# A change to a kernel

A Trainium2 kernel in raw Bass. Each change is traced through the code before it is run; then its result is given, and at the end why.

## The inputs

The reference program's inputs, by name, type and shape:

~~~text
x: float32 [64, 32, 256]
itok_B_0_7: int32 [64]
fside_8xS_0: float32 [8, 32]
itok_B_0_15: int32 [64]
L0_cond_weights: float32 [8, 32, 32]
L0_ffn_U: float32 [8, 256, 64]
L0_ffn_V: float32 [8, 64, 256]
L0_ffn_W1: float32 [256, 256]
L0_ffn_b1: float32 [256]
L0_ffn_W2: float32 [256, 8]
L0_ffn_b2: float32 [8]
L1_cond_W: float32 [16, 256, 256]
L1_cond_b: float32 [16, 256]
L1_ffn_gate_w: float32 [64, 256]
L1_ffn_w_gate: float32 [64, 176, 256]
L1_ffn_w_up: float32 [64, 176, 256]
L1_ffn_w_down: float32 [64, 256, 176]
L1_ffn_sh_gate: float32 [352, 256]
L1_ffn_sh_up: float32 [352, 256]
L1_ffn_sh_down: float32 [256, 352]
~~~

## The kernel

This version passes the check below. Parts that the changes do not touch are left out, as marked.

~~~python
from contextlib import ExitStack
import concourse.bass as bass
from concourse import mybir
F32 = mybir.dt.float32
BF16 = mybir.dt.bfloat16
I32 = mybir.dt.int32
U32 = mybir.dt.uint32
ALU = mybir.AluOpType
ACT = mybir.ActivationFunctionType
AX = mybir.AxisListType
P = 128
B, S, D = 64, 32, 256
N = B * S
NS0, NS1 = 8, 16
K0, R0 = 8, 64
E, TOPK, F, FS = 64, 6, 176, 352
CAP = 2 * ((N * TOPK + E - 1) // E)
DC = D // P
G = 4
GT = N // G
TG = GT // P
TT = N // P
BG = B // G
BT = P // S
KR = K0 * R0
KC = KR // P
TJ = CAP // P
H = P // 2
SPACED = CAP + H
SLOTS = E * SPACED
RW = 272
TOK, WGT, EID = D, D + 1, D + 1 + TOPK
QP = 32
K3 = 3 * QP
SR = 8
UN = 8
FR, FT = P, F - P
CU = 64
WROW = DC * (FR + CU + FT + FR) + D
SCH = [(0, P), (P, P), (2 * P, FS - 2 * P)]
UE = 4
NW = 16
UL = 8
E1 = E + UL
FIXED = 8
RUN = 7
KEY = 256
FREE = E - FIXED
STEP = FREE // RUN
def most_and_widths(e):
    if e < FIXED:
        return CAP, [144, 184, 248, 312, CAP]
    rank = (e - FIXED) % RUN * STEP + (e - FIXED) // RUN
    most = min(CAP, N * TOPK // (rank + 1))
    p = (FREE - rank - 0.5) / FREE
    mean = N * TOPK / E
    usual = mean + mean / 3 * (p ** 0.135 - (1 - p) ** 0.135) / 0.1975
    return most, sorted({min(most, max(H, round((usual + more) / 8) * 8)) for more in (-8, 8, 32)} | {most})
USED, UNUSED, LANDED, EXPERT = range(4)
READ = 4
assert TJ * P == CAP and G * GT == N and STEP == 8
def program(nc, x, xT, idq0, idb0, idb1, w0, fs0, W1, b1, W2, b2, VT, UT, cW, cb, gT, wblk, wdt, sgu, sd, out):
    ctx = ExitStack()
    with ctx:
        def sb(name, shape, dt=F32):
            return ctx.enter_context(nc.sbuf_tensor(name, shape, dt))
        def sem(name):
            return ctx.enter_context(nc.semaphore(name))
        slots_d = nc.dram_tensor("slot_rows", [E1 * SPACED, RW], F32).ap()
        by_expert = slots_d.rearrange("(e s) d -> e s d", s=SPACED)
        acc = [nc.dram_tensor(f"acc{j}", [N, D], F32).ap() for j in range(2)]
        ident = sb("ident", [P, P])
        identb = sb("identb", [P, P], BF16)
        tri = sb("tri", [P, P], BF16)
        onesb = sb("onesb", [P, P], BF16)
        sel = sb("sel", [3 * K0, KR], BF16)
        iota64 = sb("iota64", [P, E])
        e_off = sb("e_off", [P, E1])
        pcol = sb("pcol", [P, 1])
        iota_i = sb("iota_i", [P, E], I32)
        e_off_i = sb("e_off_i", [P, E1], I32)
        pcol_i = sb("pcol_i", [P, 1], I32)
        tokid = sb("tokid", [P, TT], I32)
        zrow = sb("zrow", [P, D])
        blank = sb("blank", [H, RW])
        i_q0 = sb("i_q0", [P, TT], I32)
        f_q0 = sb("f_q0", [P, TT])
        i_b0 = sb("i_b0", [K3, B], I32)
        i_b1 = sb("i_b1", [K3, B], I32)
        f_b0 = sb("f_b0", [K3, B])
        f_b1 = sb("f_b1", [K3, B])
        pm = sb("pm", [K3, 1])
        pa = sb("pa", [K3, 1])
        pb = sb("pb", [K3, 1])
        maskq = sb("maskq", [P, NS0, TT], U32)
        bd = sb("bd", [P, TT, P])
        fs_s = sb("fs_s", [NS0, S])
        fs3 = sb("fs3", [K3, S], BF16)
        fsr = sb("fsr", [NS0, S])
        bias0 = sb("bias0", [K3, B, S], BF16)
        cTs = sb("cTs", [P, G, DC, GT])
        W1s = sb("W1s", [P, DC, D])
        b1s = sb("b1s", [P, DC])
        W2s = sb("W2s", [P, DC, K0])
        b2s = sb("b2s", [P, K0])
        VTs = sb("VTs", [P, DC, KR])
        UTs = sb("UTs", [P, KC, D])
        cbs = sb("cbs", [NS1, D])
        cbr = sb("cbr", [NS1, D])
        cb3 = sb("cb3", [K3, D], BF16)
        ohb = sb("ohb", [K3, B, S], BF16)
        cw = sb("cw", [P, BG, DC, D])
        gTs = sb("gTs", [P, DC, E])
        sgus = sb("sgus", [P, DC, 2, FS])
        sds = sb("sds", [P, len(SCH), D])
        base = sb("base", [P, TT, D])
        x_g = sb("x_g", [P, TG, D])
        xT_g = sb("xT_g", [P, DC, GT])
        h0T = sb("h0T", [P, DC, GT])
        hT = sb("hT", [P, DC, GT])
        lg = sb("lg", [P, TG, K0])
        lgm = sb("lgm", [P, TG])
        alp = sb("alp", [P, TG, K0])
        alr = sb("alr", [P, TG, K0])
        als = sb("als", [P, TG, K0, 3], BF16)
        alT = sb("alT", [3 * K0, GT], BF16)
        spread = sb("spread", [P, 2, GT])
        z = sb("z", [P, KC, GT])
        x1T = sb("x1T", [P, DC, GT])
# ... lines 130 to 138 left out
        OH = sb("OH", [P, TOPK, TG * E])
        M = sb("M", [P, TG * E], BF16)
        mc = sb("mc", [P, TG + 1, E], BF16)
        sa = sb("sa", [P, TG * E])
        sc = sb("sc", [P, TG * E])
        slf = sb("slf", [P, TOPK, TG])
        sli = sb("sli", [P, 2, TOPK, TG], I32)
        sil = sb("sil", [P, len(SCH), GT])
        hs = sb("hs", [P, len(SCH), GT])
# ... lines 148 to 160 left out
        wcol = sb("wcol", [P, SR, TJ])
        wk = sb("wk", [P, TJ, TOPK])
        cw_flat = cw[:, :, :, :].rearrange("p s k n -> p (s k n)")
        xg = cw_flat[:, 0:UE * TJ * RW].rearrange("p (u j d) -> p u j d", j=TJ, d=RW)
# ... lines 165 to 168 left out
        ones_and_sums = xgT2[:, :, :, :].rearrange("p a k n -> p (a k n)").bitcast(BF16)
        OHb = ones_and_sums[:, 0:TOPK * TG * E].rearrange("p (k n) -> p k n", n=TG * E)
        OHt = ones_and_sums[:, TOPK * TG * E:(TOPK + 3) * TG * E].rearrange("p (k n) -> p k n", n=TG * E)
        hh = sb("hh", [P, 2, 2, CAP])
        yo = [t[:, b * TJ * D:(b + 1) * TJ * D].rearrange("p (j d) -> p j d", d=D)
# ... lines 174 to 176 left out
        flat = [t[:, :, :].rearrange("p k n -> p (k n)") for t in (h0T, hT, VTs, UTs, x1T, spread, bd, z)]
        wb = [wb2[:, 0, :], wb2[:, 1, :]] + [t[:, 0:WROW] for t in flat] + [t[:, t.shape[1] // 2:t.shape[1] // 2 + WROW] for t in flat[-2:]]
        past_rows = cw_flat[:, UE * TJ * RW:]
        wb += [past_rows[:, i * WROW:(i + 1) * WROW] for i in range(4)]
        wt_later = [W1s[:, 0, :], W1s[:, 1, :]] + [t[:, :, :].rearrange("p t e -> p (t e)") for t in (Ls, Lm)] + [sa[:, :], sc[:, :], wt_more[:, 0, :], wt_more[:, 1, :]]
        wt_later += [past_rows[:, 4 * WROW + i * D:4 * WROW + (i + 1) * D] for i in range(3)] + [wt_more[:, 2, :]]
        wt = [wt4[:, i, :] for i in range(UE)] + wt_later
        bank = [ctx.enter_context(nc.psum_tensor(f"bank{i}", [P, 512], F32)) for i in range(8)]
        bankb = bank[1][:, :].bitcast(BF16)
        COND = [6, 7, 2, 3]
        GUB = [0, 2, 4]
        SDB = [(7, 6), (7, 0)]
        def gcol(b, k, lo, n):
            o = k * (FR + CU + FT + FR) + lo
            return wb[b][:, o:o + n]
        def g_first(b, k): return gcol(b, k, 0, FR)
        def rest(b, k): return gcol(b, k, FR, CU + FT)
        def u_first(b, k): return gcol(b, k, FR + CU + FT, FR)
        def down_first(b): return wb[b][:, WROW - D:WROW]
        s_tick = sem("tick")
        s_const = sem("consts_made")
        s_dve0 = sem("dve_setup")
        s_q = sem("mixing_ids_loaded")
        s_ids = sem("bias_ids_loaded")
        s_wall = sem("mix_weights_loaded")
        s_fs = sem("mix_bias_loaded")
        s_w1 = sem("first_layer_weights_loaded")
        s_w = sem("second_layer_weights_loaded")
        s_w2 = sem("later_weights_loaded")
        s_ws = sem("shared_weights_loaded")
        s_unused = [sem(f"unused_slots_filled{i}") for i in range(UN)]
        s_x = sem("x_loaded")
        s_xT = sem("xT_loaded")
        s_mix = sem("mixed_in_psum")
        s_h0a = sem("h0_ready_scalar")
        s_h0v = sem("h0_ready_vector")
        s_hp = sem("hidden_in_psum")
        s_h = sem("hidden_ready")
        s_vx = sem("vx_in_psum")
        s_lp = sem("mixture_logits_in_psum")
        s_e = sem("mixture_exp_in")
        s_eo = sem("mixture_exp_out")
        s_al = sem("alpha_split")
        s_aTp = sem("alphaT_in_psum")
        s_aT = sem("alphaT_ready")
        s_sp = sem("spread_in_psum")
        s_spr = sem("spread_ready")
        s_z = sem("z_ready")
        s_up = sem("u_in_psum")
        s_x1 = sem("x1_ready")
        s_x1p = sem("x1_rows_in_psum")
        s_base = sem("base_ready")
        s_cw = [sem(f"cond_weights_loaded{t}") for t in range(TG)]
        s_bias0 = sem("bias0_ready")
        s_hz = sem("hidden_zeroed")
        s_cb3 = sem("bias1_parts_made")
        s_cp = sem("cond_rows_in_psum")
        s_cta = sem("cond_rows_ready_scalar")
        s_ctv = sem("cond_rows_ready_vector")
        s_cTp = sem("condT_in_psum")
        s_cTa = sem("condT_ready_scalar")
        s_cTv = sem("condT_ready_vector")
        s_cv = sem("sums_chain")
        s_rp = sem("router_logits_in_psum")
        s_m8 = sem("router_shifted")
        s_m8e = sem("router_exp_out")
        s_M = sem("choice_mask_ready")
        s_rk = sem("rank_in_psum")
        s_rkr = sem("rank_read")
        s_pair = sem("slots_ready")
        s_scat = [sem(f"rows_dispatched{g}") for g in range(G)]
        s_v = sem("vector_chain")
        s_sh = sem("shared_in_psum")
        s_sil = sem("shared_silu_ready")
        s_hs = sem("shared_hidden_ready")
        s_sdp = sem("shared_down_in_psum")
        s_sb = sem("shared_added")
        s_flags = sem("flags_ready")
        s_land = sem("rows_landed")
        s_fl = sem("flags_chain")
        s_wb = [sem(f"expert_weights_loaded{i}") for i in range(NW)]
        s_ids2 = sem("slot_ids_copied")
        s_wk = sem("slot_weights_masked")
        s_xg = [sem(f"expert_rows_loaded{i}") for i in range(UE)]
        s_xp = sem("tokensT_in_psum")
        s_xs = sem("tokensT_ready_scalar")
        s_xv = sem("tokensT_ready_vector")
        s_gu = sem("gate_up_in_psum")
        s_sg = sem("silu_ready")
        s_hh = sem("expert_hidden_ready")
        s_dp = sem("down_in_psum")
        s_ys = sem("rows_ready_scalar")
        s_yv = sem("rows_ready_vector")
        s_acc = [sem(f"rows_added{j}") for j in range(2)]
        s_yin = [[sem(f"sums{j}_loaded{q}") for q in range(G * (j + 1))] for j in range(2)]
        s_wz = sem("short_weights_padded")
        s_wz2 = sem("later_short_weights_padded")
        s_fin = sem("output_ready")
        s_out = sem("output_stored")
        def by_pieces(eng, used, work, done):
            with eng.If(used > P):
                work(0, P)
                with eng.If(used > P + H):
                    work(1, P)
                    with eng.If(used > 2 * P):
                        with eng.If(used > 2 * P + H):
                            work(2, P)
                        with eng.Else():
                            work(2, H)
                    with eng.Else():
                        eng.sem_inc(done or s_tick, 16)
                with eng.Else():
                    work(1, H)
                    eng.sem_inc(done or s_tick, 16)
            with eng.Else():
                with eng.If(used > H):
                    work(0, P)
                with eng.Else():
                    work(0, H)
                eng.sem_inc(done or s_tick, 32)
        def notes(eng):
            known = {}
            def get(what, e, u):
                lead = u % READ
                if (what, u - lead) not in known:
                    for old in [k for k in known if k[0] == what and k[1] < u - 3 * READ]:
                        del known[old]
                    known[what, u - lead] = nc.values_load_multi_w_load_instructions(
                        facts[0:1, what, bass.ds(e - lead, READ)], engines=[eng.engine],
                        skip_runtime_bounds_check_because="a count of rows clamped to 1 to CAP, a row number clamped to the table by the minimum with CAP, or the number of an expert")[1]
                return known[what, u - lead][lead]
            return get
        def all_steps(step):
            for e in range(E):
                step(e, e, first=e == 0)
        def in_rounds(eng, step):
            with eng.Fori(0, E // UL) as i:
                for u in range(UL):
                    step(i * UL + u, u)
        def weights(eng, e, b):
            eng.dma_start(wb[b], wblk[bass.ds(e, 1), :, :].rearrange("a p n -> p (a n)")).then_inc(s_wb[b], 16)
            eng.dma_start(wt[b][0:FT], wdt[bass.ds(e, 1), :, :].rearrange("a p n -> p (a n)")).then_inc(s_wb[b], 16)
        block = ctx.enter_context(nc.Block())
        LAND0 = 6
        @block.sync
        def _(sp):
            sp.sem_inc(s_xp, 2 * UE)
            sp.sem_inc(s_ids2, 2 * UE)
            sp.dma_start(i_q0[:, :], idq0).then_inc(s_q, 16)
            for q in range(BT):
                sp.dma_start(wall[q * S:(q + 1) * S], w0.rearrange("n c d -> c n d")).then_inc(s_wall, 16)
            sp.dma_start(x_g[:, :, :], x[0:GT, :].rearrange("(t p) d -> p t d", p=P)).then_inc(s_x, 16)
            sp.dma_start(fs_s[:, :], fs0).then_inc(s_fs, 16)
            sp.dma_start(i_b0[:, :], idb0.to_broadcast([K3, B])).then_inc(s_ids, 16)
            sp.dma_start(i_b1[:, :], idb1.to_broadcast([K3, B])).then_inc(s_ids, 16)
            sp.dma_start(W1s[:, :, :], W1.rearrange("(k p) n -> p k n", p=P)).then_inc(s_w1, 16)
            sp.dma_start(b1s[:, :], b1).then_inc(s_w1, 16)
            sp.dma_start(VTs[:, :, :], VT.rearrange("(k p) n -> p k n", p=P)).then_inc(s_w, 16)
            sp.dma_start(W2s[:, :, :], W2.rearrange("(k p) n -> p k n", p=P)).then_inc(s_w, 16)
            sp.dma_start(b2s[:, :], b2.rearrange("(a n) -> a n", a=1).to_broadcast([P, K0])).then_inc(s_w, 16)
            sp.dma_start(UTs[:, :, :], UT.rearrange("(k p) n -> p k n", p=P)).then_inc(s_w2, 16)
            sp.dma_start(xT_g[:, :, :], xT[:, 0:GT].rearrange("(k p) n -> p k n", p=P)).then_inc(s_xT, 16)
            sp.dma_start(cbs[:, :], cb).then_inc(s_w2, 16)
            sp.dma_start(gTs[:, :, :], gT.rearrange("(k p) n -> p k n", p=P)).then_inc(s_w2, 16)
            def cond_weights(g, t):
                for q in range(BT):
                    m = t * BT + q
                    which = sp.value_load(i_b1[0:1, g * BG + m:g * BG + m + 1], min_val=0, max_val=NS1 - 1)
                    sp.dma_start(cw[:, m, :, :], cW[bass.ds(which, 1), :, :].rearrange("a (k p) n -> p (a k) n", p=P)).then_inc(s_cw[t], 16)
            sp.wait_ge(s_ids, 32)
            for t in range(TG):
                cond_weights(0, t)
            sp.dma_start(sgus[:, :, :, :], sgu.rearrange("(k p) a n -> p k a n", p=P)).then_inc(s_ws, 16)
            for c, (lo, n) in enumerate(SCH):
                sp.dma_start(sds[0:n, c, :], sd[lo:lo + n, :]).then_inc(s_ws, 16)
            for g in range(G - 1):
                sp.wait_ge(s_mix, 2 * g + 2)
                sp.dma_start(x_g[:, :, :], x[(g + 1) * GT:(g + 2) * GT, :].rearrange("(t p) d -> p t d", p=P)).then_inc(s_x, 16)
                sp.wait_ge(s_x1, 2 * g + 2)
                sp.dma_start(xT_g[:, :, :], xT[:, (g + 1) * GT:(g + 2) * GT].rearrange("(k p) n -> p k n", p=P)).then_inc(s_xT, 16)
                for t in range(TG):
                    sp.wait_ge(s_cp, TG * g + t + 1)
                    cond_weights(g + 1, t)
            sp.wait_ge(s_wz, 1)
            weights(sp, 0, 0)
            weights(sp, 1, 1)
            sp.wait_ge(s_up, DC * G)
            weights(sp, 2, 2)
            weights(sp, 3, 3)
            sp.wait_ge(s_const, 3)
            sp.wait_ge(s_wz2, 1)
            sp.wait_ge(s_mix, DC * G)
            sp.wait_ge(s_cp, TG * G)
            sp.wait_ge(s_x1p, 2 * G)
            for e in range(UE, FIXED):
                weights(sp, e, e)
            sp.wait_ge(s_flags, 3)
            get, first = notes(sp), notes(sp)
            def fill(e, u):
                sp.dma_start(slots_d[bass.ds(get(UNUSED, e, u), H), :], blank[:, :]).then_inc(s_unused[u % UN], 16)
            for e in range(UL):
                fill(e, e)
            sp.wait_ge(s_wz2, 2)
            for e in range(FIXED, NW):
                weights(sp, first(EXPERT, e, e), e)
            for g in range(G):
                sp.wait_ge(s_scat[g], 16 * TOPK * TG)
            def loads(e, u):
                def load(j, rows):
                    sp.dma_start(xg[0:rows, u % UE, j, :], by_expert[bass.ds(expert, 1), j * P:j * P + rows, :].rearrange("a p d -> p (a d)")).then_inc(s_xg[u % UE], 16)
                used, expert = get(USED, e, u), get(EXPERT, e, u)
                sp.wait_ge(s_unused[u % UN], (16 // UN) * (e - u % UN + UN))
                sp.sem_inc(s_tick, 1)
                by_pieces(sp, used, load, s_xg[u % UE])
            def step(e, u):
                sp.wait_ge(s_xp, 2 * e + 2)
                sp.wait_ge(s_ids2, 2 * e + 2)
                sp.sem_inc(s_tick, 1)
                loads(e, u)
                fill(e + UL, u + UL)
            in_rounds(sp, step)
            for j in range(2):
                sp.wait_ge(s_land, LAND0 + E + 1 + j)
                n = TG // (j + 1)
                for q in range(TT // n):
                    sp.dma_start(yin[j][:, q * n:(q + 1) * n, :], acc[j][q * n * P:(q + 1) * n * P, :].rearrange("(t p) d -> p t d", p=P))\
                      .then_inc(s_yin[j][q], 16)
            for q in range(2 * G):
                sp.wait_ge(s_fin, q + 1)
                sp.dma_start(out[q * GT // 2:(q + 1) * GT // 2, :].rearrange("(t p) d -> p t d", p=P), base[:, q * TG // 2:(q + 1) * TG // 2, :]).then_inc(s_out, 16)
            sp.wait_ge(s_out, 16 * 2 * G)
        @block.gpsimd
        def _(pool):
            pool.sem_inc(s_land, LAND0)
            pool.memset(ident[:, :], 0.0)
            pool.memset(tri[:, :], 1.0)
            pool.memset(sel[:, :], 1.0)
            pool.memset(onesb[:, :], 1.0)
            pool.memset(blank[:, :], 0.0)
            pool.iota(e_off_i[:, :], [[SPACED, E1]], base=0, channel_multiplier=0)
            pool.iota(iota_i[:, :], [[1, E]], base=0, channel_multiplier=0)
            pool.memset(onesf[:, :], 1.0)
            pool.iota(pcol_i[:, :], [[0, 1]], base=0, channel_multiplier=1)
            pool.iota(tokid[:, :], [[P, TT]], base=0, channel_multiplier=1).then_inc(s_const, 1)
            pool.wait_ge(s_const, 1)
            pool.affine_select(out=ident[:, :], in_=ident[:, :], compare_op=ALU.not_equal, fill=1.0, base=0,
                               pattern=[[-1, P]], channel_multiplier=1)
            pool.affine_select(out=tri[:, :], in_=tri[:, :], compare_op=ALU.is_gt, fill=0.0, base=0,
                               pattern=[[1, P]], channel_multiplier=-1).then_inc(s_const, 1)
            selv = sel[:, :].rearrange("p (k r) -> p k r", r=R0)
            pool.affine_select(out=selv, in_=selv, compare_op=ALU.is_ge, fill=0.0, base=0,
                               pattern=[[-3, K0], [0, R0]], channel_multiplier=1)
            pool.iota(blank[:, TOK:TOK + 1].bitcast(I32), [[0, 1]], base=N, channel_multiplier=1).then_inc(s_const, 1)
            pool.wait_ge(s_const, 3)
            pool.affine_select(out=selv, in_=selv, compare_op=ALU.is_ge, fill=0.0, base=2,
                               pattern=[[3, K0], [0, R0]], channel_multiplier=-1)
            pool.tensor_copy(identb[:, :], ident[:, :]).then_inc(s_const, 1)
            pool.wait_ge(s_bias0, 1)
            pool.memset(zrow[:, :], 0.0).then_inc(s_const, 1)
            pool.memset(wt4[:, :, :], 0.0).then_inc(s_wz, 1)
            pool.memset(hh[:, :, :, :], 0.0).then_inc(s_hz, 1)
            pool.wait_ge(s_x1, 2)
            pool.wait_ge(s_const, 5)
            for j in range(2):
                pool.dma_start(acc[j].rearrange("(p r) d -> p r d", p=P),
                               zrow[:, :].unsqueeze(1).to_broadcast([P, N // P, D])).then_inc(s_acc[j], 16)
            for g in range(G):
                pool.wait_ge(s_pair, 2 * (g + 1))
                for t in range(TG):
                    for k in range(TOPK):
                        pool.indirect_dma_start(slots_d, bass.IndirectOffsetOnAxis(sli[:, g % 2, k, t:t + 1], 0),
                                                ctok[:, g % 2, t, :], None, bounds_check=SLOTS - 1, oob_is_err=False)\
                            .then_inc(s_scat[g], 16)
            pool.wait_ge(s_flags, 4)
            get = notes(pool)
            def scatters(e, u):
                def scatter(j, rows):
                    if j == 1:
                        pool.wait_ge(s_ys, 2 * e + 3)
                        pool.sem_inc(s_tick, 1)
                    if j == 2:
                        pool.wait_ge(s_yv, e + 2)
                        pool.sem_inc(s_tick, 1)
                    pool.indirect_dma_start(acc[u % 2], bass.IndirectOffsetOnAxis(sids[0:rows, u % SR, j:j + 1], 0),
                                            yo[u % UE][0:rows, j, :], None, bounds_check=N - 1, oob_is_err=False, compute_op=ALU.add).then_inc(s_acc[u % 2], 16)
                used, landed = get(USED, e, u), pool.value_load(facts[0:1, LANDED, bass.ds(e, 1)], min_val=16, max_val=16 * (TJ * E + TJ))
                pool.wait_ge(s_acc[u % 2], landed)
                pool.sem_inc(s_land, 1)
                pool.wait_ge(s_ys, 2 * e + 2)
                pool.sem_inc(s_tick, 1)
                by_pieces(pool, used, scatter, None)
            def step(e, u):
                scatters(e, u)
            in_rounds(pool, step)
            landed = [pool.value_load(last_wait[0:1, j:j + 1], min_val=1, max_val=16 * (TJ * E + TJ)) for j in range(2)]
            for j in range(2):
                pool.wait_ge(s_acc[j], landed[j])
                pool.sem_inc(s_land, 1)
        @block.scalar
        def _(act):
            act.sem_inc(s_ys, 1)
            def mixed(g):
                act.wait_ge(s_mix, 2 * g + 1)
                act.activation(h0T[:, 0, :], bank[0][:, :], ACT.Copy).then_inc(s_h0a, 1)
            def base_rows(g):
                for h in range(2):
                    act.wait_ge(s_x1p, 2 * g + h + 1)
                    act.activation(base[:, g * TG + 2 * h:g * TG + 2 * h + 2, :],
                                   bank[4 + h][:, :].rearrange("p (t d) -> p t d", d=D), ACT.Copy).then_inc(s_base, 1)
            def hidden(g):
                for c in range(DC):
                    act.wait_ge(s_hp, 2 * g + 1 + c)
                    act.activation(hT[:, c, :], bank[2 + c][:, :], ACT.Relu, bias=b1s[:, c:c + 1]).then_inc(s_h, 1)
            def group(g):
                act.wait_ge(s_e, g + 1)
                act.activation(alp[:, :, :], lg[:, :, :], ACT.Exp).then_inc(s_eo, 1)
                act.wait_ge(s_aTp, g + 1)
                act.activation(alT[:, :], bankb[0:3 * K0, 0:GT], ACT.Copy).then_inc(s_aT, 1)
                for c in range(KC):
                    act.wait_ge(s_sp, KC * g + c + 1)
                    if c >= 2:
                        act.wait_ge(s_z, KC * g + c - 1)
                    act.activation(spread[:, c % 2, :], bank[2 + c % 2][:, :], ACT.Copy).then_inc(s_spr, 1)
                if g >= 2:
                    act.wait_ge(s_scat[g - 2], 16 * TOPK * TG)
                for t in (0, 2):
                    act.wait_ge(s_cp, TG * g + t + 1)
                    act.activation(ctok[:, g % 2, t, 0:D], bank[COND[t]][:, 0:D], ACT.Copy).then_inc(s_cta, 1)
                act.wait_ge(s_cTp, 2 * g + 1)
                act.activation(cTs[:, g, :, 0:2 * P], bank[0][:, :].rearrange("p (k n) -> p k n", n=2 * P), ACT.Copy).then_inc(s_cTa, 1)
                if g < G - 1:
                    mixed(g + 1)
                act.wait_ge(s_m8, g + 1)
                act.activation(Lm[:, :, :], Lm[:, :, :], ACT.Exp).then_inc(s_m8e, 1)
                act.activation(v8m[:, :, :], v8m[:, :, :], ACT.Exp).then_inc(s_m8e, 1)
                if g < G - 1:
                    base_rows(g)
                    hidden(g + 1)
            def tokens(e, u):
                act.wait_ge(s_xp, 2 * (e + UE) + 1)
                act.activation(xgT[u % UE][:, 0, :], bank[0][:, 0:CAP], ACT.Copy).then_inc(s_xs, 1)
            mixed(0)
            hidden(0)
            for g in range(G):
                group(g)
            for g in range(G):
                for c, (lo, n) in enumerate(SCH):
                    if g == G - 1 and c == 2:
                        tokens(0, 0)
                    act.wait_ge(s_sh, len(SCH) * g + c + 1)
                    if g:
                        act.wait_ge(s_hs, len(SCH) * (g - 1) + c + 1)
                    act.activation(sil[0:n, c, :], bank[GUB[c]][0:n, :], ACT.Silu).then_inc(s_sil, 1)
                    if g == 0 and c == 1:
                        base_rows(G - 1)
            def step(e, u, first=False):
                if not first:
                    act.wait_ge(s_hh, 2 * e)
                act.wait_ge(s_gu, 3 * e + 1)
                act.activation(sg[:, 0, :], bank[2][:, 0:CAP], ACT.Silu).then_inc(s_sg, 1)
                act.wait_ge(s_gu, 3 * e + 2)
                act.activation(sg[0:FT, 1, :], bank[4][0:FT, 0:CAP], ACT.Silu).then_inc(s_sg, 1)
                if not first:
                    rows_out(e - 1, u - 1)
                if not (isinstance(e, int) and e >= E - 2):
                    tokens(e + 2, u + 2)
                if not first and e - 1 < E - NW:
                    weights(act, get(EXPERT, e - 1 + NW, u - 1 + NW), (u - 1) % NW)
            def rows_out(e, u):
                act.wait_ge(s_ids2, 2 * (e + UE) + 2)
                act.wait_ge(s_land, LAND0 + e - 1)
                for j in range(2):
                    act.wait_ge(s_dp, 2 * e + 1 + j)
                    act.activation(yo[u % UE][:, j, :], bank[5 + j][:, 0:D], ACT.Copy, scale=wcol[:, u % SR, j:j + 1]).then_inc(s_ys, 1)
            act.wait_ge(s_flags, 3)
            get = notes(act)
            tokens(1, 1)
            all_steps(step)
            rows_out(E - 1, E - 1)
        @block.vector
        def _(dve):
            v = nc.vector
            links = [0]
            def link(ins):
                links[0] += 1
                ins.then_inc(s_v, 1)
                dve.wait_ge(s_v, links[0])
            def mixed(g):
                dve.wait_ge(s_mix, 2 * g + 2)
                v.tensor_copy(h0T[:, 1, :], bank[1][:, :]).then_inc(s_h0v, 1)
            dve.sem_inc(s_yv, 1)
            v.memset(gath0[:, :, :], 0.0)
            v.memset(bd[:, 0:TG, :], 0.0)
            v.memset(mc[:, :, :], 0.0)
            v.memset(unused[:, :], 0.0)
            v.memset(ctok[:, :, :, EID + TOPK:RW], 0.0)
            v.memset(fs3[:, :], 0.0)
            v.memset(cb3[:, :], 0.0)
# ... lines 575 to 582 left out
            def mixing(lo, hi):
                for n in range(NS0):
                    link(v.copy_predicated(gath0[:, lo:hi, :], maskq[:, n, lo:hi].unsqueeze(2).to_broadcast([P, hi - lo, S]),
                                           wall[:, n, :].unsqueeze(1).to_broadcast([P, hi - lo, S])))
                for q in range(BT):
                    last = v.tensor_copy(bd[q * S:(q + 1) * S, lo:hi, q * S:(q + 1) * S], gath0[q * S:(q + 1) * S, lo:hi, :])
                last.then_inc(s_dve0, 1)
            def biases(lo, hi):
                v.tensor_tensor(bias0[:, lo:hi, :], f_b0[:, lo:hi].unsqueeze(2).to_broadcast([K3, hi - lo, S]),
                                fs3[:, :].unsqueeze(1).to_broadcast([K3, hi - lo, S]), ALU.mult).then_inc(s_bias0, 1)
# ... lines 593 to 614 left out
            def cond_bias():
                dve.wait_ge(s_w2, 48)
                link(v.tensor_copy(cb3[0:NS1, :], cbs[:, :]))
                link(v.tensor_tensor(cbr[:, :], cbs[:, :], cb3[0:NS1, :], ALU.subtract))
                link(v.tensor_copy(cb3[QP:QP + NS1, :], cbr[:, :]))
                link(v.tensor_copy(cbs[:, :], cb3[QP:QP + NS1, :]))
                link(v.tensor_tensor(cbr[:, :], cbr[:, :], cbs[:, :], ALU.subtract))
                v.tensor_copy(cb3[2 * QP:2 * QP + NS1, :], cbr[:, :]).then_inc(s_cb3, 1)
            def shared_hidden(g, c):
                n = SCH[c][1]
                dve.wait_ge(s_sil, len(SCH) * g + c + 1)
                v.tensor_tensor(hs[0:n, c, :], sil[0:n, c, :], bank[GUB[c] + 1][0:n, :], ALU.mult).then_inc(s_hs, 1)
            def shared_add(g, halves=range(2)):
                for h in halves:
                    dve.wait_ge(s_sdp, 2 * g + h + 1)
                    rows2 = base[:, g * TG + 2 * h:g * TG + 2 * h + 2, :]
                    v.tensor_tensor(rows2, rows2, bank[SDB[g == G - 1][h]][:, :].rearrange("p (t d) -> p t d", d=D), ALU.add).then_inc(s_sb, 1)
            def slots_begun():
                link(v.tensor_tensor(sc[:, :], sc[:, :], sa[:, :], ALU.add))
                link(v.tensor_tensor(OH[:, :, :], OHb[:, :, :], sc[:, :].unsqueeze(1).to_broadcast([P, TOPK, TG * E]), ALU.mult))
            def slots_summed(g):
                link(v.reduce_sum(slf[:, :, :], OH[:, :, :].rearrange("p k (t e) -> p k t e", e=E), AX.X))
                v.tensor_copy(sli[:, g % 2, :, :], slf[:, :, :]).then_inc(s_pair, 1)
            def choice_weights(g):
                dve.wait_ge(s_m8e, 2 * g + 2)
                link(v.reduce_sum(zs[:, :], Lm[:, :, :], AX.X))
                link(v.reciprocal(zs[:, :], zs[:, :]))
                link(v.tensor_tensor(v8m[:, :, :], v8m[:, :, :], zs[:, :].unsqueeze(2).to_broadcast([P, TG, 8]), ALU.mult))
                link(v.reduce_sum(s6[:, :], v8m[:, :, 0:TOPK], AX.X))
                link(v.tensor_scalar(s6[:, :], s6[:, :], 1e-20, None, ALU.add))
                link(v.reciprocal(s6[:, :], s6[:, :]))
                v.tensor_copy(ctok[:, g % 2, :, EID:EID + TOPK], i8f[:, :, 0:TOPK])
                v.tensor_tensor(ctok[:, g % 2, :, WGT:WGT + TOPK], v8m[:, :, 0:TOPK],
                                s6[:, :].unsqueeze(2).to_broadcast([P, TG, TOPK]), ALU.mult).then_inc(s_pair, 1)
            def group(g):
                last_group = g == G - 1
                dve.wait_ge(s_lp, g + 1)
                link(v.tensor_tensor(lg[:, :, :], bank[0][:, 0:TG * K0].rearrange("p (t k) -> p t k", k=K0),
                                     b2s[:, :].unsqueeze(1).to_broadcast([P, TG, K0]), ALU.add))
                link(v.reduce_max(lgm[:, :], lg[:, :, :], AX.X))
                v.tensor_tensor(lg[:, :, :], lg[:, :, :], lgm[:, :].unsqueeze(2).to_broadcast([P, TG, K0]),
                                ALU.subtract).then_inc(s_e, 1)
                dve.wait_ge(s_eo, g + 1)
                link(v.reduce_sum(lgm[:, :], alp[:, :, :], AX.X))
                link(v.reciprocal(lgm[:, :], lgm[:, :]))
                link(v.tensor_tensor(alp[:, :, :], alp[:, :, :], lgm[:, :].unsqueeze(2).to_broadcast([P, TG, K0]), ALU.mult))
                link(v.tensor_copy(als[:, :, :, 0], alp[:, :, :]))
                link(v.tensor_tensor(alr[:, :, :], alp[:, :, :], als[:, :, :, 0], ALU.subtract))
                link(v.tensor_copy(als[:, :, :, 1], alr[:, :, :]))
                link(v.tensor_tensor(alr[:, :, :], alr[:, :, :], als[:, :, :, 1], ALU.subtract))
                v.tensor_copy(als[:, :, :, 2], alr[:, :, :]).then_inc(s_al, 1)
                if g:
                    slots_begun()
                else:
                    cond_bias()
                for c in range(KC):
                    if g and c == 2:
                        slots_summed(g - 1)
                    elif c == 2:
                        v.tensor_scalar(ohb[:, :, :], f_b1[:, :].unsqueeze(2).to_broadcast([K3, B, S]), pm[:, 0:1], None, ALU.is_equal).then_inc(s_cb3, 1)
                    dve.wait_ge(s_vx, KC * g + c + 1)
                    dve.wait_ge(s_spr, KC * g + c + 1)
                    v.tensor_tensor(z[:, c, :], spread[:, c % 2, :], bank[4 + c][:, :], ALU.mult).then_inc(s_z, 1)
                if g == 0:
                    biases(BG, B)
                dve.wait_ge(s_xT, 16 * g + 16)
                for c in range(DC):
                    dve.wait_ge(s_up, DC * g + c + 1)
                    v.tensor_tensor(x1T[:, c, :], xT_g[:, c, :], bank[c][:, :], ALU.add).then_inc(s_x1, 1)
                if g >= 2:
                    dve.wait_ge(s_scat[g - 2], 16 * TOPK * TG)
                for t in (1, 3):
                    dve.wait_ge(s_cp, TG * g + t + 1)
                    v.tensor_copy(ctok[:, g % 2, t, 0:D], bank[COND[t]][:, 0:D]).then_inc(s_ctv, 1)
                v.tensor_copy(ctok[:, g % 2, :, TOK].bitcast(I32), tokid[:, g * TG:(g + 1) * TG])
                dve.wait_ge(s_cTp, 2 * g + 2)
                v.tensor_copy(cTs[:, g, :, 2 * P:4 * P], bank[1][:, :].rearrange("p (k n) -> p k n", n=2 * P)).then_inc(s_cTv, 1)
                dve.wait_ge(s_rp, g + 1)
                link(v.tensor_copy(Ls[:, :, :].rearrange("p t e -> p (t e)"), bank[6][:, 0:TG * E]))
                for t in range(TG):
                    last = v.max(v8[:, t, :], Ls[:, t, :])
                link(last)
                v.tensor_tensor(Lm[:, :, :], Ls[:, :, :], v8[:, :, 0:1].to_broadcast([P, TG, E]), ALU.subtract)
                v.tensor_tensor(v8m[:, :, :], v8[:, :, :], v8[:, :, 0:1].to_broadcast([P, TG, 8]), ALU.subtract).then_inc(s_m8, 1)
                if not last_group:
                    mixed(g + 1)
                for t in range(TG):
                    last = v.max_index(i8[:, t, :], v8[:, t, :], Ls[:, t, :])
                link(last)
                v.tensor_copy(mc[:, 0, :], mc[:, TG, :])
                link(v.tensor_copy(i8f[:, :, :], i8[:, :, :]))
                for k in range(TOPK):
                    last = v.tensor_tensor(OHb[:, k, :].rearrange("p (t e) -> p t e", e=E),
                                           iota64[:, :].unsqueeze(1).to_broadcast([P, TG, E]),
                                           i8f[:, :, k:k + 1].to_broadcast([P, TG, E]), ALU.is_equal)
                link(last)
                with nc.allow_low_precision(reason="counts up to 16 are exact"):
                    link(v.tensor_tensor(OHt[:, :, :], OHb[:, 0:3, :], OHb[:, 3:6, :], ALU.add))
                    link(v.tensor_tensor(M[:, :], OHt[:, 0, :], OHt[:, 1, :], ALU.add))
                    link(v.tensor_tensor(M[:, :], M[:, :], OHt[:, 2, :], ALU.add))
                    for t in range(TG):
                        last = v.tensor_tensor(mc[:, t + 1, :], mc[:, t, :], M[:, t * E:(t + 1) * E], ALU.add)
                        if t < TG - 1:
                            link(last)
                last.then_inc(s_M, 1)
                if last_group:
                    shared_hidden(0, 0)
                else:
                    choice_weights(g)
                dve.wait_ge(s_rk, g + 1)
                v.tensor_scalar(sa[:, :], bank[6][:, TG * E:2 * TG * E], float(CAP), float(SLOTS), ALU.is_ge, ALU.mult)
                v.tensor_tensor(sc[:, :].rearrange("p (t e) -> p t e", e=E), bank[6][:, TG * E:2 * TG * E].rearrange("p (t e) -> p t e", e=E),
                                e_off[:, 0:E].unsqueeze(1).to_broadcast([P, TG, E]), ALU.add).then_inc(s_rkr, 1)
                if last_group:
                    last = v.tensor_scalar(unused[:, 0:E], bank[6][:, 0:E], float(CAP), None, ALU.min)
                    last.then_inc(s_fl, 1)
                dve.wait_ge(s_rkr, g + 1)
                if last_group:
                    slots_begun()
                    slots_summed(g)
                    shared_hidden(0, 1)
                    shared_hidden(0, 2)
                    choice_weights(g)
            for g in range(G):
                group(g)
            steps = [1]
            def flink(ins):
                steps[0] += 1
                ins.then_inc(s_fl, 1)
                dve.wait_ge(s_fl, steps[0])
            part = [OH[:, :, :].rearrange("p k n -> p (k n)")[:, i * E:(i + 1) * E] for i in range(5)]
            key, top, place, ids, count = part
            def keys_sorted():
                flink(v.tensor_scalar(ids, iota64[:, :], -1.0, float(E), ALU.mult, ALU.add))
                flink(v.scalar_tensor_tensor(key, unused[:, 0:E], float(KEY), ids, ALU.mult, ALU.add))
                flink(v.tensor_copy(place[:, 0:FIXED], key[:, 0:FIXED]))
                flink(v.memset(key[:, 0:FIXED], 0.0))
                for r in range(FREE // 8):
                    flink(v.max(top[:, 8 * r:8 * r + 8], key))
                    if r < FREE // 8 - 1:
                        flink(v.scalar_tensor_tensor(key, key, top[:, 8 * r + 7:8 * r + 8], key, ALU.is_lt, ALU.mult))
# ... lines 756 to 776 left out
            def padded(which):
                for t in which:
                    last = v.memset(t, 0.0)
                last.then_inc(s_wz2, 1)
# ... lines 781 to 788 left out
            def tokens(e, u):
                dve.wait_ge(s_xp, 2 * (e + UE) + 2)
                v.tensor_copy(xgT[u % UE][:, 1, :], bank[1][:, 0:CAP]).then_inc(s_xv, 1)
# ... lines 792 to 802 left out
            def slots(e, u):
# ... lines 804 to 807 left out
                if u:
                    dve.wait_ge(s_ids2, 2 * (e + UE) + 1)
                    dve.sem_inc(s_tick, 1)
                v.scalar_tensor_tensor(wk[:, :, :], xg[:, u % UE, :, EID:EID + TOPK], iota64[:, bass.ds(e, 1)],
                                       xg[:, u % UE, :, WGT:WGT + TOPK], ALU.is_equal, ALU.mult).then_inc(s_wk, 1)
                dve.wait_ge(s_wk, e + 1)
                dve.sem_inc(s_tick, 1)
                v.reduce_sum(wcol[:, u % SR, :], wk[:, :, :], AX.X).then_inc(s_ids2, 1)
            def rows_out(e, u):
                dve.wait_ge(s_ids2, 2 * (e + UE) + 2)
                dve.wait_ge(s_land, LAND0 + e - 1)
                dve.wait_ge(s_dp, 2 * e + 2)
                v.tensor_scalar(yo[u % UE][:, 2, :], bank[7][:, 0:D], wcol[:, u % SR, 2:3], None, ALU.mult).then_inc(s_yv, 1)
# ... lines 821 to 855 left out
            def vx_part(o, c):
                return mm(bank[4 + o][:, :], VTs[:, c, o * P:(o + 1) * P], h0T[:, c, :], start=c == 0, stop=c == DC - 1)
            def vx(o):
                vx_part(o, 0)
                vx_part(o, 1).then_inc(s_vx, 1)
            def mix(g):
                pe.wait_ge(s_x, 16 * g + 16)
                for c in range(DC):
                    for t in range(TG):
                        mm(bank[c][:, t * P:(t + 1) * P], x_g[:, t, c * P:(c + 1) * P], bd[:, g * TG + t, :], start=t == 0, stop=False)
                    if g == 0:
                        pe.wait_ge(s_bias0, 1)
                    mm(bank[c][:, :], onesb[0:K3, :], bias0[:, g * BG:(g + 1) * BG, :].rearrange("p b s -> p (b s)"),
                       start=False, stop=True).then_inc(s_mix, 1)
            def base_rows(g):
                for h in range(2):
                    for c in range(DC):
                        for t in (2 * h, 2 * h + 1):
                            last = tr(bank[4 + h][:, (t % 2) * D + c * P:(t % 2) * D + (c + 1) * P], x1T[:, c, t * P:(t + 1) * P], ident[:, :])
                    last.then_inc(s_x1p, 1)
# ... lines 876 to 907 left out
                def spread_alpha(c):
                    if c >= 2:
                        pe.wait_ge(s_spr, KC * g + c - 1)
                    mm(bank[2 + c % 2][:, :], sel[:, c * P:(c + 1) * P], alT[:, :], start=True, stop=True).then_inc(s_sp, 1)
# ... lines 912 to 940 left out
                def condT(t):
                    pe.wait_ge(s_ctv if t % 2 else s_cta, 2 * g + t // 2 + 1)
                    for c in range(DC):
                        last = tr(bank[t // 2][:, c * 2 * P + (t % 2) * P:c * 2 * P + (t % 2 + 1) * P], ctok[:, g % 2, t, c * P:(c + 1) * P], ident[:, :])
                    if t % 2:
                        last.then_inc(s_cTp, 1)
                def router(t):
                    pe.wait_ge(s_cTv if t >= 2 else s_cTa, g + 1)
                    for c in range(DC):
                        last = mm(bank[6][:, t * E:(t + 1) * E], cTs[:, g, c, t * P:(t + 1) * P], gTs[:, c, :], start=c == 0, stop=c == DC - 1)
                    if t == TG - 1:
                        last.then_inc(s_rp, 1)
# ... lines 953 to 1021 left out
                def turn(c, j):
                    return tr(bank[c][:, j * P:(j + 1) * P], xg[:, u % UE, j, c * P:(c + 1) * P], ident[:, :])
# ... lines 1024 to 1048 left out
                def gate_up(n):
                    for o, w, m in ((2, g_first, FR), (4, rest, CU + FT), (3, u_first, FR)):
                        if first and o == 4:
                            pe.wait_ge(s_hs, len(SCH) * G)
                        if not first and o != 2:
                            pe.wait_ge(s_hh, 2 * e - 1 if o == 4 else 2 * e)
                        for c in range(DC):
                            ins = mm(bank[o][0:m, 0:n], w(b, c), xgT[u % UE][:, c, 0:n], start=c == 0, stop=c == DC - 1)
                        ins.then_inc(s_gu, 1)
                def by_widths(each):
                    if len(each) == 1:
                        gate_up(each[0])
                        return
                    mid = len(each) // 2
                    with pe.If(used > each[mid - 1]):
                        by_widths(each[mid:])
                    with pe.Else():
                        by_widths(each[:mid])
# ... lines 1067 to 1074 left out
                def tile(j):
                    o = bank[5 + j][:, 0:D]
                    mm(o, hh[:, u % 2, 0, j * P:(j + 1) * P], down_first(u % NW), start=True, stop=False)
                    return mm(o, hh[:, u % 2, 1, j * P:(j + 1) * P], wt[u % NW], start=False, stop=True)
# ... lines 1079 to 1116 left out
IN = ["x", "xT", "idq0", "idb0", "idb1", "w0", "fs0", "W1", "b1", "W2", "b2", "VT", "UT", "cW", "cb", "gT", "wblk", "wdt", "sgu", "sd"]
def kernel(x, itok_B_0_7, fside_8xS_0, itok_B_0_15, L0_cond_weights, L0_ffn_U, L0_ffn_V, L0_ffn_W1, L0_ffn_b1,
# ... lines 1119 to 1125 left out
    def packed(w_gate, w_up, w_down):
        g = np.asarray(w_gate).transpose(0, 2, 1).reshape(E, DC, P, F).transpose(0, 2, 1, 3)
        u = np.asarray(w_up).transpose(0, 2, 1).reshape(E, DC, P, F).transpose(0, 2, 1, 3)
        gap = np.zeros((E, P, DC, CU - FT), g.dtype)
        gu = np.concatenate([g, gap, u[..., FR:], u[..., :FR]], axis=3).reshape(E, P, WROW - D)
        d = np.asarray(w_down).transpose(0, 2, 1)
        return np.concatenate([gu, d[:, :FR]], axis=2), d[:, FR:]
# ... lines 1133 to 1149 left out
    for name in IN:
        a = np.ascontiguousarray(arrays[name])
        arrays[name] = a
        aps.append(nc.dram_tensor(f"in_{name}", a.shape, mybir.dt.from_np(a.dtype), kind="ExternalInput").ap())
    out = nc.dram_tensor("out_y", (N, D), F32, kind="ExternalOutput").ap()
# ... lines 1155 to 1158 left out
~~~

## The check

Each version is built for the chip and then run in the instruction-level simulator with its race detector on. The run must end, and the outputs must be finite and agree with the reference within bounds. A version can fail by a data race, a semaphore race, a deadlock, NaN or inf, wrong values, a read of memory that it has not written, or a refusal by the build. The simulator fills memory that was never written with NaN and refuses most reads of bytes that still belong to an earlier tile.

## Change 1, to the kernel above

~~~diff
--- before.py
+++ after.py
@@ -56,6 +56,7 @@
     mean = N * TOPK / E
     usual = mean + mean / 3 * (p ** 0.135 - (1 - p) ** 0.135) / 0.1975
     return most, sorted({min(most, max(H, round((usual + more) / 8) * 8)) for more in (-8, 8, 32)} | {most})
+FLY = 3
 USED, UNUSED, LANDED, EXPERT = range(4)
 READ = 4
 assert TJ * P == CAP and G * GT == N and STEP == 8
@@ -244,7 +245,7 @@
         s_rk = sem("rank_in_psum")
         s_rkr = sem("rank_read")
         s_pair = sem("slots_ready")
-        s_scat = [sem(f"rows_dispatched{g}") for g in range(G)]
+        s_scat = [[sem(f"rows_dispatched{g}_{i}") for i in range(FLY)] for g in range(G)]
         s_v = sem("vector_chain")
         s_sh = sem("shared_in_psum")
         s_sil = sem("shared_silu_ready")
@@ -380,7 +381,8 @@
             for e in range(FIXED, NW):
                 weights(sp, first(EXPERT, e, e), e)
             for g in range(G):
-                sp.wait_ge(s_scat[g], 16 * TOPK * TG)
+                for landed in s_scat[g]:
+                    sp.wait_ge(landed, 16 * TOPK * TG // FLY)
             def loads(e, u):
                 def load(j, rows):
                     sp.dma_start(xg[0:rows, u % UE, j, :], by_expert[bass.ds(expert, 1), j * P:j * P + rows, :].rearrange("a p d -> p (a d)")).then_inc(s_xg[u % UE], 16)
@@ -444,9 +446,12 @@
                 pool.wait_ge(s_pair, 2 * (g + 1))
                 for t in range(TG):
                     for k in range(TOPK):
+                        sent = t * TOPK + k
+                        if sent >= FLY:
+                            pool.wait_ge(s_scat[g][sent % FLY], 16 * (sent // FLY))
                         pool.indirect_dma_start(slots_d, bass.IndirectOffsetOnAxis(sli[:, g % 2, k, t:t + 1], 0),
                                                 ctok[:, g % 2, t, :], None, bounds_check=SLOTS - 1, oob_is_err=False)\
-                            .then_inc(s_scat[g], 16)
+                            .then_inc(s_scat[g][sent % FLY], 16)
             pool.wait_ge(s_flags, 4)
             get = notes(pool)
             def scatters(e, u):
@@ -498,7 +503,8 @@
                         act.wait_ge(s_z, KC * g + c - 1)
                     act.activation(spread[:, c % 2, :], bank[2 + c % 2][:, :], ACT.Copy).then_inc(s_spr, 1)
                 if g >= 2:
-                    act.wait_ge(s_scat[g - 2], 16 * TOPK * TG)
+                    for landed in s_scat[g - 2]:
+                        act.wait_ge(landed, 16 * TOPK * TG // FLY)
                 for t in (0, 2):
                     act.wait_ge(s_cp, TG * g + t + 1)
                     act.activation(ctok[:, g % 2, t, 0:D], bank[COND[t]][:, 0:D], ACT.Copy).then_inc(s_cta, 1)
@@ -682,7 +688,8 @@
                     dve.wait_ge(s_up, DC * g + c + 1)
                     v.tensor_tensor(x1T[:, c, :], xT_g[:, c, :], bank[c][:, :], ALU.add).then_inc(s_x1, 1)
                 if g >= 2:
-                    dve.wait_ge(s_scat[g - 2], 16 * TOPK * TG)
+                    for landed in s_scat[g - 2]:
+                        dve.wait_ge(landed, 16 * TOPK * TG // FLY)
                 for t in (1, 3):
                     dve.wait_ge(s_cp, TG * g + t + 1)
                     v.tensor_copy(ctok[:, g % 2, t, 0:D], bank[COND[t]][:, 0:D]).then_inc(s_ctv, 1)
~~~

### Trace

1. The diff, hunk by hunk.
 - Constants: a new name, `FLY = 3`.
 - Semaphores: `s_scat` goes from 4 semaphores to 4 lists of 3, named `rows_dispatched{g}_{i}`.
 - sync: the wait on `s_scat[g]` at 16·TOPK·TG becomes three waits at 16·TOPK·TG//FLY.
 - gpsimd: `sent = t * TOPK + k`; from the fourth scatter of a group on, a wait on `s_scat[g][sent % FLY]`; each scatter increments that same semaphore by 16. Buffers `sli`, `ctok` and `slots_d` are read or written as before.
 - scalar: for g ≥ 2 the wait on group g-2 becomes three waits, ahead of the copies into `ctok`.
 - vector: the same replacement, ahead of its copies into `ctok`.

2. Do the names and the number of semaphores hold at build time? `FLY` is defined at module level before `program`. The comprehension gives distinct names such as `rows_dispatched0_0` to `rows_dispatched3_2`. In the printed list, the scalars and lists from `s_tick` to `s_out` add up to 123: 11 up to `s_ws`, 8 `s_unused`, 21 from `s_x` to `s_base`, 4 `s_cw`, 17 from `s_bias0` to `s_pair`, 4 `s_scat`, 9 from `s_v` to `s_fl`, 16 `s_wb`, 2, 4 `s_xg`, 9, 2 `s_acc`, 12 `s_yin`, 4. The change adds 8, making 131. The Trainium skill's overview gives 256 hardware semaphores per NeuronCore, so 125 remain for what the block and runtime take.

3. Is the division exact? TOPK = 6 and TG = GT // P = 512 // 128 = 4, so a group has 24 scatters. `16 * TOPK * TG // FLY` is 384 // 3 = 128. Residue 0 has sent = 0, 3, ..., 21, which is eight scatters; residue 1 has 1, 4, ..., 22, eight; residue 2 has 2, 5, ..., 23, eight. Each semaphore therefore ends at 8 · 16 = 128, which is exactly the waited value. No remainder can leave a waiter short.

4. The gpsimd loop, by hand. For g = 0, sent = 0, 1, 2 go out with no new wait and will take their three semaphores to 16. At sent = 3 the wait is `s_scat[0][0]` ≥ 16·1; only scatter 0 has incremented it. At sent = 4, semaphore 1 ≥ 16, due to scatter 1. Middle, sent = 12 (t = 2, k = 0): semaphore 0 ≥ 64, due to 0, 3, 6, 9. Last, sent = 23: semaphore 2 ≥ 16·7 = 112, due to 2, 5, ..., 20, seven scatters. For g = 1 the list is fresh, so the count begins at 0 again; no reset or carry-over is involved.

5. Could a scatter wait on itself or on a later one? At sent = s the required value is 16·(s // 3), and the earlier scatters with that residue number s // 3. All of them precede the wait in the gpsimd program. They are already issued, and a transfer does not wait on the engine that issued it. Their inputs, `sli` and `ctok`, are ready by `pool.wait_ge(s_pair, 2 * (g + 1))`. The queue cannot block on itself.

6. Can different increments meet one wait? The skill's DMA page warns that two transfers in flight on one semaphore let partial counts from the later one satisfy a wait meant for the earlier. Here scatter 3 increments semaphore 0 only after the wait for 16 has passed, so scatter 0 has posted its full 16 before scatter 3 exists. The same holds for 6 after 3, and so on to 21 after 18. At most one transfer per semaphore is in flight, so 16·k can only mean the first k. This closes it more tightly than a shared count would.

7. What of the readers on sync, scalar and vector? They wait for 128 on each of the three semaphores of a group. 128 is the sum of every increment the semaphore ever gets, so no subset meets it. Three waits together cover all 24 scatters, as the one wait at 384 did. The order in which the three are waited on does not matter, since the values never fall.

8. Is `ctok[:, g % 2]` still safe to overwrite? For g = 2, scalar passes the three waits on group 0 before `act.activation(ctok[:, g % 2, t, 0:D], ...)`, and vector does likewise before its copies for t = 1, 3, `TOK` and, later, `WGT` and `EID` in `choice_weights`. Group 0 is the last reader of that half. For g = 3 the pair is group 1.

9. And `sli[:, g % 2]`? `slots_summed(g - 1)` runs in group g at c == 2, before that group's wait. For g = 3 it writes half 0 for group 2, last read by group 0. Vector waited on all of `s_scat[0]` in group 2, earlier in its own program. For the last group, `slots_summed(3)` writes half 1, last read by group 1, and the wait on `s_scat[1]` stands in group 3 above it. Covered.

10. Does holding back gpsimd form a cycle across engines? Scalar in group 2 needs group 0's scatters; those need `s_pair` at 2, which comes from vector's `choice_weights(0)` and from `slots_summed(0)` in group 1. Vector reaches both before its own wait in group 2. Group 1's scatters need `s_pair` at 4, given by `slots_summed(1)` at c == 2 of group 2; that lies after no wait on group 1. Before this loop gpsimd has already issued the zeroing of `acc`, `zrow`, `wt4` and `hh`, so nothing upstream is held by the new waits. After it come `s_flags`, the expert steps and the last waits on `s_acc`.

11. Do slot rows become readable too early? `loads` on sync reads `by_expert` only after the loop over all four groups with three waits each. The fills of `blank` still start at `UNUSED` rows before that loop, as earlier. No scatter gained a new destination; `slots_d`, `bounds_check=SLOTS - 1` and the index column are unchanged.

12. Shadowed names: `landed` in gpsimd is a later local in `scatters` and a list after the rounds, and the new loop there uses only `sent`. On sync, `landed` is a loop name with no other use. On scalar and vector it is local to `group`. A use of `s_scat` in the parts left out (flags, slots, step) cannot be seen; every printed use indexes the new list.

13. Weighing: no fault appears in the printed lines. The riskiest access is the overwrite of `ctok[:, g % 2]` by scalar and vector from g = 2 on while earlier scatters might still read it; `for landed in s_scat[g - 2]:` with the wait at 128 closes it. The version is expected to pass, with scatters merely limited to three in flight.

Verdict before the run: it passes the check (chance of passing: 94 in 100).

### Result

The version passed the check. It also gave the right result on a Trainium2 chip.

## Why change 1 passed

A near version failed with a semaphore race:

~~~text
SemaphoreRace: Pool (I-1945) waits for semaphore $161 rows_dispatched0 >= 16, which can be met by Pool (I-1936) (incremented it to 16) and also by Pool (I-1942) (incremented it to 48): on hardware the wait may pass after either.
~~~

From that version to this one:

~~~diff
--- before.py
+++ after.py
@@ -57,4 +57,5 @@
     usual = mean + mean / 3 * (p ** 0.135 - (1 - p) ** 0.135) / 0.1975
     return most, sorted({min(most, max(H, round((usual + more) / 8) * 8)) for more in (-8, 8, 32)} | {most})
+FLY = 3
 USED, UNUSED, LANDED, EXPERT = range(4)
 READ = 4
@@ -245,5 +246,5 @@
         s_rkr = sem("rank_read")
         s_pair = sem("slots_ready")
-        s_scat = [sem(f"rows_dispatched{g}") for g in range(G)]
+        s_scat = [[sem(f"rows_dispatched{g}_{i}") for i in range(FLY)] for g in range(G)]
         s_v = sem("vector_chain")
         s_sh = sem("shared_in_psum")
@@ -381,5 +382,6 @@
                 weights(sp, first(EXPERT, e, e), e)
             for g in range(G):
-                sp.wait_ge(s_scat[g], 16 * TOPK * TG)
+                for landed in s_scat[g]:
+                    sp.wait_ge(landed, 16 * TOPK * TG // FLY)
             def loads(e, u):
                 def load(j, rows):
@@ -446,9 +448,9 @@
                     for k in range(TOPK):
                         sent = t * TOPK + k
-                        if sent >= 3:
-                            pool.wait_ge(s_scat[g], 16 * (sent - 2))
+                        if sent >= FLY:
+                            pool.wait_ge(s_scat[g][sent % FLY], 16 * (sent // FLY))
                         pool.indirect_dma_start(slots_d, bass.IndirectOffsetOnAxis(sli[:, g % 2, k, t:t + 1], 0),
                                                 ctok[:, g % 2, t, :], None, bounds_check=SLOTS - 1, oob_is_err=False)\
-                            .then_inc(s_scat[g], 16)
+                            .then_inc(s_scat[g][sent % FLY], 16)
             pool.wait_ge(s_flags, 4)
             get = notes(pool)
@@ -502,5 +504,6 @@
                     act.activation(spread[:, c % 2, :], bank[2 + c % 2][:, :], ACT.Copy).then_inc(s_spr, 1)
                 if g >= 2:
-                    act.wait_ge(s_scat[g - 2], 16 * TOPK * TG)
+                    for landed in s_scat[g - 2]:
+                        act.wait_ge(landed, 16 * TOPK * TG // FLY)
                 for t in (0, 2):
                     act.wait_ge(s_cp, TG * g + t + 1)
@@ -686,5 +689,6 @@
                     v.tensor_tensor(x1T[:, c, :], xT_g[:, c, :], bank[c][:, :], ALU.add).then_inc(s_x1, 1)
                 if g >= 2:
-                    dve.wait_ge(s_scat[g - 2], 16 * TOPK * TG)
+                    for landed in s_scat[g - 2]:
+                        dve.wait_ge(landed, 16 * TOPK * TG // FLY)
                 for t in (1, 3):
                     dve.wait_ge(s_cp, TG * g + t + 1)
~~~

The weak place is the new throttle on gpsimd: a wait for an early scatter while later scatters are in flight.

In the near version each group has one semaphore, and `pool.wait_ge(s_scat[g], 16 * (sent - 2))` at sent = 3 asks for 16. Scatters 0, 1 and 2 are all out and all increment it. The message says so: I-1945 waits for `rows_dispatched0 >= 16`, which I-1936 (to 16) or I-1942 (to 48) can meet. The value therefore does not say which scatter landed. The rule is in the message and in the Trainium skill's DMA page: the 16 arrives as separate increments from SDMA engines that finish independently, so two transfers in flight on one semaphore can fill each other's count.

Here `.then_inc(s_scat[g][sent % FLY], 16)` with `pool.wait_ge(s_scat[g][sent % FLY], 16 * (sent // FLY))` rotates three semaphores. Scatter 3 increments number 0 only after scatter 0's full 16; scatter 23 goes out after number 2 reaches 112 from seven scatters. Each semaphore has at most one transfer in flight, so only one set of increments can meet each wait. The original kernel shared one semaphore safely because it waited only for the full 384. The near version on a chip is not run.

The trace in hindsight. Step 6 decided it: "At most one transfer per semaphore is in flight" is what separates this version from the near one, and step 4's values 16, 64 and 112 recount correctly. Steps 3 and 7 hold too: 24 scatters split 8, 8, 8, each semaphore ending at 128. Step 2's 123 and 131 semaphores recount correctly. Step 13's "limited to three in flight" holds only within a group: each group has its own three semaphores, so the first three scatters of a group go out with no wait for the last three of the group before, and up to six can be in flight there. This does no harm, since no semaphore is shared between groups. Step 13 also names the `ctok` overwrite as the riskiest access, whereas the near version broke at the throttle wait that step 6 had closed. The pass, on simulator and chip, shows no failure from the semaphore count or a hang; step 12's doubt about `s_scat` in left-out lines is settled for the build and these runs.

To carry over. When a change limits DMAs in flight by waiting for an early one, check that no other unfinished DMA increments the semaphore waited on, unless that increment is ordered after the wait or after the increments that the wait counts. Rotating as many semaphores as transfers allowed in flight, each waited to its full count before reuse, meets this.
